# A change to a kernel

A Trainium2 kernel in raw Bass for eight cores. Each change is traced through the code before it is run; then its result is given, and at the end why.

## The inputs

From the reference program:

~~~python
kernel_name = 'mk_seq_preln_d1_jaxref_2048_b43df5'
~~~

The reference program's inputs, by name, type and shape, before any split over the cores:

~~~text
L0_attn_x: float32 [4, 4096, 2048]
L0_attn_Wq: float32 [2048, 2048]
L0_attn_bq: float32 [2048]
L0_attn_Wk: float32 [2048, 2048]
L0_attn_bk: float32 [2048]
L0_attn_Wv: float32 [2048, 2048]
L0_attn_bv: float32 [2048]
L0_attn_Wo: float32 [2048, 2048]
L0_attn_bo: float32 [2048]
L0_ffn_w_gate: float32 [8192, 2048]
L0_ffn_w_up: float32 [8192, 2048]
L0_ffn_w_down: float32 [2048, 8192]
~~~

## The kernel

This version passes the check below. Parts that the changes do not touch are left out, as marked.

~~~python
import numpy as np
from contextlib import ExitStack
import concourse.bass as bass
import concourse.mybir as mybir
from concourse.bass_utils import run_bass_kernel_spmd
F32 = mybir.dt.float32
BF16 = mybir.dt.bfloat16
FP8 = mybir.dt.float8e4
I32 = mybir.dt.int32
AF = mybir.ActivationFunctionType
ALU = mybir.AluOpType
AX = mybir.AxisListType
D = 2048
S = 4096
NH = 16
DH = 128
DF = 8192
OWN = 2048
NIC = D // 128
NW_OWN = OWN // 512
NW_KV = S // 512
NKB = S // 128
TWO_PI = 2.0 * np.pi
CH = float(np.round(TWO_PI * 2 ** 11) * 2.0 ** -11)
CM = float(np.round((TWO_PI - CH) * 2 ** 25) * 2.0 ** -25)
CL = float(np.round((TWO_PI - CH - CM) * 2 ** 39) * 2.0 ** -39)
CR = float(np.float32(TWO_PI - CH - CM - CL))
IH = float(np.float32(1.0 / TWO_PI))
IL = float(np.float32(1.0 / TWO_PI - IH))
PH = float(np.float32(np.pi / 2))
PM2 = float(np.float32(np.pi / 2 - PH))
PL2 = float(np.float32(np.pi / 2 - PH - PM2))
PIM = float(np.nextafter(np.float32(np.pi), np.float32(0.0)))
MAGIC = float(3 * 2 ** 51)
RND = float(3 * 2 ** 22)
SCALE = float(np.float32(1.0 / np.sqrt(128.0)))
class _RInst:
    __slots__ = ("incs",)
    def __init__(self):
        self.incs = []
    def then_inc(self, sem, val=1):
        self.incs.append((sem, val))
        return self
class Rec:
    FUSE = ("tensor_tensor", "tensor_scalar", "scalar_tensor_tensor", "tensor_copy",
            "tensor_reduce", "reciprocal", "memset", "activation")
    def __init__(self, name):
        self.name = name
        self.ops = []
        self.seen = {}
    def _op(self, meth, *a, **k):
        inst = _RInst()
        self.ops.append((meth, a, k, inst))
        return inst
    def __getattr__(self, meth):
        if meth.startswith("_") or meth in ("name", "ops", "seen", "replay"):
            raise AttributeError(meth)
        return lambda *a, **k: self._op(meth, *a, **k)
# ... lines 59 to 78 left out
    def __init__(self, h, name):
        self.h = h
        self.name = name
        self.v = 0
    def inc(self, inst, n=1):
        inst.then_inc(self.h, n)
        self.v += n
        return self.v
def build_program(upto=99):
    nc = bass.Bass("TRN2", target_bir_lowering=False)
    d_xkv = nc.dram_tensor("xkv", [S, D], F32, kind="ExternalInput")
    d_WqT = nc.dram_tensor("WqT", [D, D], F32, kind="ExternalInput")
    d_WkT = nc.dram_tensor("WkT", [D, D], F32, kind="ExternalInput")
    d_WvT = nc.dram_tensor("WvT", [D, D], F32, kind="ExternalInput")
    d_WoT = nc.dram_tensor("WoT", [D, D], F32, kind="ExternalInput")
    d_bqT = nc.dram_tensor("bqT", [128, NH], F32, kind="ExternalInput")
    d_bkT = nc.dram_tensor("bkT", [128, NH], F32, kind="ExternalInput")
    d_bqS = nc.dram_tensor("bqS", [128, NH], F32, kind="ExternalInput")
    d_bkS = nc.dram_tensor("bkS", [128, NH], F32, kind="ExternalInput")
    d_bvb = nc.dram_tensor("bvb", [128, D], F32, kind="ExternalInput")
    d_bob = nc.dram_tensor("bob", [128, D], F32, kind="ExternalInput")
    d_wgT = nc.dram_tensor("wgT", [D, DF], F32, kind="ExternalInput")
    d_wuT = nc.dram_tensor("wuT", [D, DF], F32, kind="ExternalInput")
    d_wdT = nc.dram_tensor("wdT", [DF, D], F32, kind="ExternalInput")
    d_qpos = nc.dram_tensor("qpos", [1, OWN], F32, kind="ExternalInput")
    d_pos = nc.dram_tensor("pos", [1, NKB + 128], F32, kind="ExternalInput")
    d_kpos = nc.dram_tensor("kpos", [128, NKB], F32, kind="ExternalInput")
    d_jcol = nc.dram_tensor("jcol", [128, 1], F32, kind="ExternalInput")
    d_sgn = nc.dram_tensor("sgn", [128, 1], F32, kind="ExternalInput")
    d_ident = nc.dram_tensor("ident", [128, 128], F32, kind="ExternalInput")
    d_out = nc.dram_tensor("out", [OWN, D], F32, kind="ExternalOutput")
    d_xlnkv = nc.dram_tensor("xlnkv", [S, D], BF16)
    d_qT = nc.dram_tensor("qTd", [D, OWN], BF16)
    d_kT = nc.dram_tensor("kTd", [D, S], BF16)
    d_v = nc.dram_tensor("vd", [NH, 128, NKB, 128], BF16)
    d_x1 = nc.dram_tensor("x1d", [OWN, D], F32)
    d_xint = nc.dram_tensor("xintd", [OWN, D], BF16)
    d_h = nc.dram_tensor("hd", [NW_OWN, DF // 512, 128, 2048], F32)
    d_wdt = nc.dram_tensor("wdtd", [4, 8, 128, 4096], FP8)
    Y = Rec("sync")
    T = Rec("tensor")
    V = Rec("vector")
    Sc = Rec("scalar")
    G = Rec("gpsimd")
    RECS = [Y, T, V, Sc, G]
    st = ExitStack()
    sems = []
    def mksem(name):
        s = Sem(st.enter_context(nc.semaphore(name)), name)
        sems.append(s)
        return s
    sT = mksem("sT")
    sV = mksem("sV")
    sS = mksem("sS")
    sG = mksem("sG")
    dm = {n: mksem("d_" + n) for n in
          ["misc", "x0", "x1", "xt0", "xt1", "w0", "st0", "st1", "q0", "q1",
           "kv0", "kv1", "c0", "c1", "h0", "h1", "o0", "o1", "p0", "p1",
           "g0", "g1", "u0", "u1", "dd0", "dd1", "wr0", "wr1", "wr2", "tn0",
           "tn1", "wa0", "wa1", "wb0", "wb1", "gx0", "gx1", "gs0", "gs1", "gi",
           "W0", "W1", "W2", "xl0", "xl1", "xl2", "ls0", "ls1", "bv", "bv1", "vs0", "vs1",
           "r0", "r1", "r2"] + [f"t{w}" for w in range(8)]}
    def wait(rec, *toks):
        for sem, val in toks:
            if val > rec.seen.get(sem.name, 0):
                rec.seen[sem.name] = val
                rec.wait_ge(sem.h, val)
    def barrier_all():
        for r in RECS:
            wait(r, *[(s, s.v) for s in sems])
    sb = lambda name, shape, dt: st.enter_context(nc.sbuf_tensor(name, shape, dt))
    g_ones_row = sb("g_ones_row", [1, 128], F32)
    g_ones_col = sb("g_ones_col", [128, 1], F32)
    g_ident = sb("g_ident", [128, 128], BF16)
    g_sxinv = sb("g_sxinv", [128, NW_OWN * 4], F32)
    g_rec127 = sb("g_rec127", [128, 1], F32)
    g_hamax = sb("g_hamax", [128, NW_OWN * 4], F32)
    wstats = {}
    for mi in range(3):
        wstats[mi] = (sb(f"p4a_swn{mi}", [128, 1], F32),
                      sb(f"p4a_tau{mi}", [128, 1], F32),
                      sb(f"p4a_ntau{mi}", [128, 1], F32))
    pA = st.enter_context(ExitStack())
    sbA = lambda name, shape, dt: pA.enter_context(nc.sbuf_tensor(name, shape, dt))
# ... lines 163 to 166 left out
    sb01 = lambda name, shape, dt: p01.enter_context(nc.sbuf_tensor(name, shape, dt))
# ... lines 168 to 179 left out
    big = [st.enter_context(nc.psum_tensor(f"big{i}", [128, 1024], F32)) for i in range(2)]
    pb = [big[i // 2][:, (i % 2) * 512:(i % 2 + 1) * 512] for i in range(4)]
    pb += [st.enter_context(nc.psum_tensor(f"pb{i}", [128, 512], F32))[:] for i in (4, 5)]
    prel = [(sT, 0)] * 8
    def vop(meth, *a, **k):
        wait(V, (sV, sV.v))
        return sV.inc(getattr(V, meth)(*a, **k))
    def sop(meth, *a, **k):
        wait(Sc, (sS, sS.v))
        return sS.inc(getattr(Sc, meth)(*a, **k))
    def gop(meth, *a, **k):
        wait(G, (sG, sG.v))
        return sG.inc(getattr(G, meth)(*a, **k))
    def top(meth, *a, **k):
        return sT.inc(getattr(T, meth)(*a, **k))
    gop("memset", g_ones_row[:], 1.0)
    gop("memset", g_ones_col[:], 1.0)
    gop("memset", g_onesb[:], 1.0)
    gop("memset", g_sel[:], 0.0)
    gop("memset", g_sel[:, 15:16], 1.0)
    gop("memset", g_Bd[:], 0.0)
    gop("memset", g_c10k[:], 10000.0)
    gop("memset", g_c127[:], 127.0)
    gop("memset", g_sxinv[:], 0.0)
    memtok = (sG, sG.v)
    with ExitStack() as p1:
        sb1 = lambda name, shape, dt: p1.enter_context(nc.sbuf_tensor(name, shape, dt))
        banks = pb + [p1.enter_context(nc.psum_tensor(f"p1b{i}", [128, 512], F32))[:]
                      for i in (6, 7)]
        xT = [sb1(f"p1_xT{w}", [128, NIC * 512], BF16) for w in range(NW_KV)]
        W0f, W1f, W2f = [sb1(f"p1_W{i}", [128, 4096], F32) for i in range(3)]
        R1 = sb1("p1_R1", [128, 6144], F32)
        bvt = sb1("p1_bv", [128, 512], F32)
        vo = [sb1(f"p1_vo{i}", [128, 512], BF16) for i in range(2)]
        lnS = sb1("p1_lnS", [128, 3 * 32], F32)
        wcol = sb1("p1_wcol", [128, 64], F32)
        wtot = sb1("p1_wtot", [128, 6], F32)
        wa_tot = sb1("p1_watot", [1, 1], F32)
        wat = [R1[:, 4096 + i * 1024:5120 + i * 1024] for i in range(2)]
        posr = W0f[0:1, 1792:1952]
        qposr = vo[0][0:1, 0:256].bitcast(F32)
        xsem = [dm["xl0"], dm["xl1"], dm["xl2"]]
        x7 = xT[7][:].bitcast(F32)
        xb = [R1[:, 0:2048], R1[:, 2048:4096], x7[:, 0:2048]]
        lnb = [R1[:, 4096:5120].bitcast(BF16), x7[:, 2048:3072].bitcast(BF16)]
        NEARLY = 24
        xslot = [b % 3 if b < NEARLY else b % 2 for b in range(NKB)]
        lslot = [b % 2 if b < NEARLY else 0 for b in range(NKB)]
        def x_load(b):
            xsem[xslot[b]].inc(Sc.dma_start(xb[xslot[b]], d_xkv.ap()[b * 128:(b + 1) * 128, :]),
                               16)
        def x_load_after(b):
            later = [c for c in range(b + 1, NKB) if xslot[c] == xslot[b]]
            if later:
                x_load(later[0])
        for b in range(3):
            x_load(b)
        for ap_d, t_s in [(d_jcol, g_jcol), (d_sgn, g_sgn), (d_bqT, g_bqT), (d_bkT, g_bkT),
                          (d_bqS, g_bqS), (d_bkS, g_bkS), (d_kpos, g_kpos)]:
            dm["misc"].inc(Y.dma_start(t_s[:], ap_d.ap()), 16)
        dm["misc"].inc(Y.dma_start(qposr, d_qpos.ap()[0:1, 0:128]), 16)
        bvsem = {0: dm["bv"], 1: dm["bv1"]}
        bvbuf = {0: R1[:, 5120:5632], 1: R1[:, 5632:6144], 2: bvt[:], 3: bvt[:]}
        def bv_load(g, *frees):
            wait(Y, *frees)
            bvsem[g % 2].inc(Y.dma_start(bvbuf[g], d_bvb.ap()[:, g * 512:(g + 1) * 512]), 16)
            return (bvsem[g % 2], bvsem[g % 2].v)
        bvtok = {g: bv_load(g) for g in range(2)}
        bvtok[2] = bv_load(2)
        misctok = (dm["misc"], dm["misc"].v)
        wld = [dm["W0"], dm["W1"], dm["W2"]]
        wtok = {}
        KQ = [(k, g) for k in ("k", "q") for g in range(8)]
        WV = [W0f, W1f, W2f, W1f]
        WSRC = {"v": d_WvT, "k": d_WkT, "q": d_WqT}
        wbuf = {("v", g): WV[g][:].bitcast(BF16) for g in range(4)}
        wsm = {("v", g): wld[(0, 1, 2, 1)[g]] for g in range(4)}
        for j, u in enumerate(KQ):
            o = ((j + 1) % 2) * 2048
            wbuf[u] = W0f[:, o:o + 2048].bitcast(BF16)
            wsm[u] = (wld[0], wld[2])[j % 2]
        def W_load(u, *frees):
            wait(G, *frees)
            cw = 512 if u[0] == "v" else 256
            for part in range(4):
                src = WSRC[u[0]].ap()[part * 512:(part + 1) * 512,
                                      u[1] * cw:(u[1] + 1) * cw].rearrange(
                    "(c p) o -> p c o", p=128)
                dst = wbuf[u][:, part * 4 * cw:(part + 1) * 4 * cw].rearrange(
                    "p (c o) -> p c o", c=4)
                wsm[u].inc(G.dma_start(dst, src), 16)
            wtok[u] = (wsm[u], wsm[u].v)
        W_load(("v", 0))
        W_load(("v", 1))
        dm["w0"].inc(G.dma_start(g_ident[:], d_ident.ap()), 16)
        identtok = (dm["w0"], dm["w0"].v)
        W_load(("v", 2))
        wait(V, memtok)
        vop("reciprocal", g_c127[:], g_c127[:])
        wait(T, (sV, sV.v), memtok)
        top("matmul", banks[7][:, 0:1], g_ones_row[:], g_c127[:], start=True, stop=True)
        wait(T, misctok)
        top("matmul", banks[6][:, 0:128], g_ones_row[:], qposr, start=True, stop=True)
        wait(V, (sT, sT.v), misctok)
        vop("tensor_copy", g_rec127[:], banks[7][:, 0:1])
        vop("tensor_scalar", g_mask2[:, 0:128], banks[6][:, 0:128], g_kpos[:, 0:1], None,
            ALU.is_ge)
        vop("tensor_scalar", g_mask2[:, 128:256], banks[6][:, 0:128], g_kpos[:, 4:5], None,
            ALU.is_ge)
        bankfree = {i: (sV, sV.v) for i in range(8)}
        lsem = [dm["ls0"], dm["ls1"]]
        lfree = [None, None]
        lntok = {}
        def ln_stats(b):
            sl = xslot[b]
            st3 = lnS[:, (b % 3) * 32:(b % 3 + 1) * 32]
            wait(V, (xsem[sl], xsem[sl].v))
            for i in range(4):
                sV.inc(V.bn_stats(st3[:, i * 6:(i + 1) * 6], xb[sl][:, i * 512:(i + 1) * 512]))
            vop("bn_aggr", st3[:, 24:26], st3[:, 0:24])
            vop("tensor_scalar", st3[:, 26:27], st3[:, 25:26], 1e-5, None, ALU.add)
            wait(Sc, (sV, sV.v))
            sop("activation", st3[:, 27:28], st3[:, 26:27], AF.Ln)
            sop("activation", st3[:, 28:29], st3[:, 27:28], AF.Exp, bias=0.0, scale=-0.5)
            return (sS, sS.v)
        def ln_norm(b, rtok):
            sl = xslot[b]
            so = lslot[b]
            st3 = lnS[:, (b % 3) * 32:(b % 3 + 1) * 32]
            wait(V, rtok)
            vop("scalar_tensor_tensor", st3[:, 29:30], st3[:, 24:25], -1.0, st3[:, 28:29],
                ALU.mult, ALU.mult)
            wait(Sc, (sV, sV.v))
            if lfree[so]:
                wait(Sc, lfree[so])
            sop("activation", lnb[so], xb[sl], AF.Identity, bias=st3[:, 29:30],
                scale=st3[:, 28:29])
            wait(Sc, (sS, sS.v))
            lsem[so].inc(Sc.dma_start(d_xlnkv.ap()[b * 128:(b + 1) * 128, :], lnb[so]), 16)
            lfree[so] = lntok[b] = (lsem[so], lsem[so].v)
            x_load_after(b)
        xttok = {}
        def xT_load(w):
            wait(Y, *[lntok[b] for b in range(4 * w, 4 * w + 4)])
            for ic in range(NIC):
                dm[f"t{w}"].inc(Y.dma_start(
                    xT[w][:, ic * 512:(ic + 1) * 512],
                    d_xlnkv.ap()[w * 512:(w + 1) * 512, ic * 128:(ic + 1) * 128],
                    transpose=True), 16)
            xttok[w] = (dm[f"t{w}"], dm[f"t{w}"].v)
        vsem = [dm["vs0"], dm["vs1"]]
        vfree = [None, None]
        nbank = [0]
        nvo = [0]
        vlast = {}
        def v_unit(b, g):
            w = b // 4
            bk = nbank[0] % 7
            nbank[0] += 1
            wb = wbuf[("v", g)]
            wait(T, wtok[("v", g)], xttok[w], bankfree[bk])
            for ic in range(NIC):
                m = T.matmul(banks[bk], xT[w][:, ic * 512 + (b % 4) * 128:
                                              ic * 512 + (b % 4 + 1) * 128],
                             wb[:, ic * 512:(ic + 1) * 512],
                             start=(ic == 0), stop=(ic == NIC - 1))
            sT.inc(m)
            vlast[g] = (sT, sT.v)
            e = nvo[0] % 2
            nvo[0] += 1
            wait(V, (sT, sT.v), bvtok[g])
            if vfree[e]:
                wait(V, vfree[e])
            sV.inc(V.tensor_tensor(vo[e][:], banks[bk], bvbuf[g], ALU.add))
            bankfree[bk] = (sV, sV.v)
            wait(Y, (sV, sV.v))
            vsem[e].inc(Y.dma_start(
                d_v.ap()[g * 4:(g + 1) * 4, :, b, :].rearrange("h p d -> p h d"),
                vo[e][:].rearrange("p (h d) -> p h d", h=4)), 16)
            vfree[e] = (vsem[e], vsem[e].v)
        VLAG = 8
        for b in range(NKB + VLAG):
            if b < NKB:
                rt = ln_stats(b)
            if b >= VLAG:
                for g in range(2):
                    v_unit(b - VLAG, g)
            if b < NKB:
                ln_norm(b, rt)
                if b % 4 == 3:
                    xT_load(b // 4)
        lnend = (sS, sS.v)
        W_load(("v", 3), vlast[1])
        W_load(("k", 0), vlast[0])
        items = []
        for mi, (wd, Rr, Cc) in enumerate([(d_wgT, D, DF), (d_wuT, D, DF), (d_wdT, DF, D)]):
            for ti in range(Rr // 128):
                for c in range(Cc // 1024):
                    items.append((mi, wd.ap()[ti * 128:(ti + 1) * 128, c * 1024:(c + 1) * 1024]))
        wsem = [dm["wb0"], dm["wb1"]]
        wfree = [(sV, sV.v)] * 2
        wi = [0]
        wpend = []
        def wa_load():
            k = wi[0]
            if k >= len(items):
                return
            wi[0] += 1
            sl = k % 2
            wait(Y, wfree[sl])
            wsem[sl].inc(Y.dma_start(wat[sl], items[k][1]), 16)
            wpend.append((k, (wsem[sl], wsem[sl].v)))
        def wa_reduce():
            if not wpend:
                return
            k, tok = wpend.pop(0)
            sl = k % 2
            j = k % 64
            if sl == 0:
                wait(V, tok, *([wcoltok[0]] if j == 0 and k else []))
                sV.inc(V.tensor_reduce(wcol[:, j // 2:j // 2 + 1], wat[sl], AX.X, ALU.add,
                                       apply_absolute_value=True))
                wfree[sl] = (sV, sV.v)
            else:
                wait(Sc, tok, *([wcoltok[0]] if j == 1 and k > 1 else []))
                sS.inc(Sc.activation(wat[sl], wat[sl], AF.Abs,
                                     accum_out=wcol[:, 32 + j // 2:33 + j // 2]))
                wfree[sl] = (sS, sS.v)
            if j == 63:
                wait(V, (sS, sS.v), (sV, sV.v))
                vop("tensor_reduce", wtot[:, k // 64:k // 64 + 1], wcol[:], AX.X, ALU.add)
                wcoltok[0] = (sV, sV.v)
            wa_load()
        wcoltok = [None]
        wa_n = [0]
        def wa_step():
            n = (wa_n[0] + 1) * 3 // 2 - wa_n[0] * 3 // 2
            wa_n[0] += 1
            for _ in range(n):
                wa_reduce()
        wa_load()
        wa_load()
        tt = [W0f[:, i * 320:(i + 1) * 320] for i in range(4)]
        tsm = W0f[:, 1280:1344]
        ttab = W0f[:, 1344:1664]
        tbase = W0f[:, 1664:1792]
        wait(Y, vlast[0])
        dm["misc"].inc(Y.dma_start(posr, d_pos.ap()), 16)
        postok = (dm["misc"], dm["misc"].v)
        hi, lo, w1, w2 = tt
        NT = NKB + 128
        def tables():
# ... lines 432 to 435 left out
            vop("tensor_scalar", tsm[0:1, 1:2], tsm[0:1, 0:1], -1.0 / 64.0, None, ALU.mult)
            bk = nbank[0] % 7
            nbank[0] += 1
            wait(T, (sV, sV.v), bankfree[bk], postok)
            top("matmul", banks[bk][:, 0:1], g_ones_row[:], tsm[0:1, 1:2], start=True, stop=True)
            top("matmul", banks[bk][:, 128:128 + NT], g_ones_row[:], posr, start=True,
# ... lines 442 to 484 left out
        def table_block(b, which):
            sinP, cosP = ttab[:, NKB:NT], ttab[:, NT + NKB:2 * NT]
            tab, c0 = (Ctab, 0) if which == 0 else (Stab, 64)
            out = tab[:, b * 128:(b + 1) * 128]
            vop("tensor_scalar", out, cosP, tbase[:, c0 + b:c0 + b + 1], None, ALU.mult)
            vop("scalar_tensor_tensor", out, sinP, tbase[:, c0 + 32 + b:c0 + 33 + b], out,
                ALU.mult, ALU.add)
# ... lines 492 to 544 left out
        def square():
            i, kind, h, w, nw, rtok, dtok = sqq.pop(0)
            e3 = i % 3
            wait(Sc, rtok, sqfree[e3])
            sS.inc(Sc.activation(sq[e3], ro[e3], AF.Square))
            rofree[e3] = [dtok, (sS, sS.v)]
            normq.append((i, kind, h, w, nw, (sS, sS.v)))
        def norm():
            i, kind, h, w, nw, stok = normq.pop(0)
            e3 = i % 3
            wait(T, stok)
            if w == 0:
                wait(T, pNfree[0])
            top("matmul", pN[0:16, :], g_sel[:, 15 - w:31 - w], sq[e3],
                start=(w == 0), stop=(w == nw - 1))
            sqfree[e3] = (sT, sT.v)
            if w == nw - 1:
                wait(V, (sT, sT.v))
                nm = nmk if kind == "k" else nmq
                vop("tensor_reduce", nm[0:16, h:h + 1], pN[0:16, :], AX.X, ALU.max)
                pNfree[0] = (sV, sV.v)
# ... lines 566 to 569 left out
        for gi, u in enumerate(KQ):
# ... lines 571 to 575 left out
            for hh in range(2):
                h = g * 2 + hh
                for w in range(nw):
                    xw = w if kind == "k" else 2 * w
                    bk = nbank[0] % 7
                    nbank[0] += 1
                    wait(T, wtok[u], bankfree[bk])
                    for ic in range(NIC):
                        m = T.matmul(banks[bk], wb[:, ic * 256 + hh * 128:
# ... lines 585 to 603 left out
            wlast[gi] = (sT, sT.v)
        while ropeq:
            rope_tail()
        while sqq:
            square()
        while normq:
            norm()
        while wpend:
            wa_reduce()
        for mi, (Rr, Cc) in enumerate([(D, DF), (D, DF), (DF, D)]):
            b_swn, b_tau, b_ntau = wstats[mi]
            wait(V, (sS, sS.v))
            vop("tensor_tensor", wtot[:, 2 * mi:2 * mi + 1], wtot[:, 2 * mi:2 * mi + 1],
                wtot[:, 2 * mi + 1:2 * mi + 2], ALU.add)
            wait(T, (sV, sV.v), bankfree[mi])
            top("matmul", banks[mi][0:1, 0:1], wtot[:, 2 * mi:2 * mi + 1], g_ones_col[:],
                start=True, stop=True)
            wait(V, (sT, sT.v))
            vop("tensor_scalar", wa_tot[:], banks[mi][0:1, 0:1], 1.0 / (Rr * Cc), 1e-5,
                ALU.mult, ALU.max)
            wait(T, (sV, sV.v))
            top("matmul", banks[mi][:, 0:1], g_ones_row[:], wa_tot[:], start=True, stop=True)
            wait(V, (sT, sT.v))
            vop("tensor_scalar", b_swn[:], banks[mi][:, 0:1], -1.0, None, ALU.mult)
            vop("tensor_scalar", b_tau[:], banks[mi][:, 0:1], 0.5, None, ALU.mult)
            vop("tensor_scalar", b_ntau[:], banks[mi][:, 0:1], -0.5, None, ALU.mult)
        identf = R1[:, 4096:4224]
        wait(V, identtok, *wfree)
        vop("tensor_copy", identf, g_ident[:])
        wait(T, (sV, sV.v), *[bankfree[b] for b in (3, 4)])
        for j, nm in enumerate((nmk, nmq)):
            sT.inc(T.transpose(banks[3 + j][:, 0:128], nm, identf))
            wait(V, (sT, sT.v))
            vop("tensor_reduce", g_nB[0:16, j:j + 1], banks[3 + j][0:16, 0:16], AX.X, ALU.max)
        wait(Sc, (sV, sV.v))
        sop("activation", g_nB[0:16, 0:2], g_nB[0:16, 0:2], AF.Ln)
        wait(V, (sS, sS.v))
        vop("tensor_tensor", g_nB[0:16, 2:3], g_nB[0:16, 0:1], g_nB[0:16, 1:2], ALU.add)
        wait(Sc, (sV, sV.v))
        sop("activation", g_nB[0:16, 3:4], g_nB[0:16, 2:3], AF.Exp, bias=0.0, scale=0.5)
        wait(V, (sS, sS.v))
        vop("tensor_scalar", g_Bd[0:16, :], g_ident[0:16, 0:16], g_nB[0:16, 3:4], -SCALE,
            ALU.mult, ALU.mult)
        wait(T, (sV, sV.v), bankfree[5])
        top("matmul", banks[5][:, 0:NH], ones128, g_Bd[:], start=True, stop=True)
        wait(V, (sT, sT.v))
# ... lines 650 to 654 left out
    NTB = OWN // 128
    with ExitStack() as p2:
        sb2 = lambda name, shape, dt: p2.enter_context(nc.sbuf_tensor(name, shape, dt))
        pb67 = [p2.enter_context(nc.psum_tensor(f"p2b{i}", [128, 512], F32)) for i in (6, 7)]
        psum_s, psum_o = pb67
        ctxp = [pb[4], pb[5]]
        Wosb = sb2("p2_Wo", [128, NIC * D], BF16)
        NKV = 3
        qTb = [sb2(f"p2_qT{i}", [128, 512], BF16) for i in range(NKV)]
        kTb = [sb2(f"p2_kT{i}", [128, S], BF16) for i in range(NKV)]
        vb = [sb2(f"p2_v{i}", [128, S], BF16) for i in range(NKV)]
        NEB = 4
        LAG = 3
        Eb = [sb2(f"p2_E{i}", [128, 1024], BF16) for i in range(NEB)]
        rinv = [sb2(f"p2_rinv{i}", [128, 512], F32) for i in range(2)]
        ctxT = [sb2(f"p2_ctxT{i}", [128, NH * 512], BF16) for i in range(2)]
        xres = [sb2(f"p2_xr{i}", [128, D], F32) for i in range(2)]
        x1b = [sb2(f"p2_x1{i}", [128, D], F32) for i in range(2)]
        xib = sb2("p2_xi", [128, D], BF16)
        bst = sb2("p2_bst", [128, 24], F32)
        bag = [sb2(f"p2_bag{i}", [128, 2], F32) for i in range(2)]
        rs = [sb2(f"p2_rs{i}", [128, 1], F32) for i in range(2)]
        cw = [sb2(f"p2_cw{i}", [128, 1], F32) for i in range(6)]
        g_bob = sb2("p2_bob", [128, D], F32)
        dm["misc"].inc(Y.dma_start(g_bob[:], d_bob.ap()), 16)
        bobtok = (dm["misc"], dm["misc"].v)
        wsem = dm["w0"]
        for part in range(4):
            rows = d_WoT.ap()[part * 512:(part + 1) * 512, :].rearrange(
                "(c p) o -> p c o", p=128)
            dst3 = Wosb[:, part * 4 * D:(part + 1) * 4 * D].rearrange(
                "p (c o) -> p c o", c=4)
            wsem.inc(G.dma_start(dst3, rows), 16)
# ... lines 688 to 691 left out
        def load_head(n):
            if n >= len(heads):
                return
            t, h = heads[n]
            sl = n % NKV
            if hfree[sl]:
                wait(Y, hfree[sl])
            W = 1024 * (t + 1)
            hsem[sl].inc(Y.dma_start(qTb[sl][:], d_qT.ap()[h * 128:(h + 1) * 128,
                                                           t * 512:(t + 1) * 512]), 16)
            hsem[sl].inc(Y.dma_start(kTb[sl][:, :W], d_kT.ap()[h * 128:(h + 1) * 128, :W]), 16)
            hsem[sl].inc(Y.dma_start(
                vb[sl][:, :W], d_v.ap()[h].rearrange("p k d -> p (k d)")[:, :W]), 16)
            htok.append((hsem[sl], hsem[sl].v))
        load_head(0)
        load_head(1)
        load_head(2)
        def pairs_of(t):
            diag = [(8 * t + j, 8 * t + 4 + j, j * 128) for j in range(4)]
            return diag + [(2 * i, 2 * i + 1, None) for i in range(4 * t)]
        scfree = [(sS, 0), (sS, 0)]
        Efree = [None] * NEB
        sumfree = [(sS, 0)]
        ctxfree = [(sV, 0), (sV, 0)]
        ctxTfree = [None, None]
        ctxdone = {}
# ... lines 718 to 726 left out
        def xr_load(tb):
# ... lines 728 to 734 left out
            def add_bo():
                wait(V, tok, bobtok)
                xrtok[tb] = (sV, vop("tensor_tensor", xres[sl][:], xres[sl][:], g_bob[:],
                                     ALU.add))
            return add_bo
        def ln2(tb):
# ... lines 741 to 745 left out
            def store_x1():
                wait(G, (sV, sV.v))
                x1sem[sl].inc(G.dma_start(d_x1.ap()[tb * 128:(tb + 1) * 128, :], x1[:]), 16)
            def stats(i):
                def f():
                    if i == 0:
                        store_x1()
                    vop("bn_stats", bst[:, i * 6:(i + 1) * 6], x1[:, i * 512:(i + 1) * 512])
                return f
            def aggr():
                vop("bn_aggr", bag[sl][:], bst[:])
                vop("tensor_scalar", rs[sl][:], var, 1e-5, None, ALU.add)
                wait(Sc, (sV, sV.v))
                sop("activation", rs[sl][:], rs[sl][:], AF.Ln)
                sop("activation", rs[sl][:], rs[sl][:], AF.Exp, bias=0.0, scale=-0.5)
            def fmax():
                vop("tensor_reduce", mx, x1[:], AX.X, ALU.max)
            def fmin():
                vop("tensor_reduce", mn, x1[:], AX.X, ALU.min)
            def cols():
                vop("tensor_tensor", a, mx, mean, ALU.subtract)
                vop("tensor_tensor", b, mean, mn, ALU.subtract)
                vop("tensor_tensor", a, a, b, ALU.max)
                wait(V, (sS, sS.v))
                vop("tensor_tensor", a, a, rs[sl][:], ALU.mult)
                vop("tensor_scalar", a, a, 1e-5, None, ALU.max)
                vop("tensor_scalar", g_sxinv[:, tb:tb + 1], a, g_rec127[:], None, ALU.mult)
                vop("reciprocal", b, g_sxinv[:, tb:tb + 1])
                vop("tensor_tensor", s6, rs[sl][:], b, ALU.mult)
                vop("tensor_tensor", s7, mean, s6, ALU.mult)
                vop("tensor_scalar", s7, s7, -1.0, None, ALU.mult)
            def scale():
                wait(V, (x1sem[sl], x1sem[sl].v))
                vop("tensor_scalar", x1[:], x1[:], s6, s7, ALU.mult, ALU.add)
            def rnd():
                wait(V, *xifree)
                vop("tensor_scalar", xib[:], x1[:], RND, -RND, ALU.add, ALU.add)
                x1free[sl] = [(sV, sV.v)]
                wait(G, (sV, sV.v))
                xisem.inc(G.dma_start(d_xint.ap()[tb * 128:(tb + 1) * 128, :], xib[:]), 16)
                xifree[:] = [(xisem, xisem.v)]
            return [stats(0), stats(1), stats(2), stats(3), aggr, fmax, fmin, cols, scale, rnd]
        def wo_group(w, g, bank):
            tbl, dmc = g // 4, g % 4
            tb = w * 4 + tbl
            def mm(c):
                def f():
                    if c == 0:
                        wait(T, (wsem, wsem.v), ctxdone[(w, NH - 1)])
                        if bank in wofree:
                            wait(T, wofree[bank])
                    m = T.matmul(WOB[bank],
                                 ctxT[w % 2][:, c * 512 + tbl * 128:c * 512 + (tbl + 1) * 128],
# ... lines 799 to 806 left out
            def evac():
                if tb not in xrtok:
                    pend.pop(tb)()
                wait(V, (sT, sT.v), xrtok[tb], *(x1free[tb % 2] if dmc == 0 else []))
                vop("tensor_tensor", x1b[tb % 2][:, dmc * 512:(dmc + 1) * 512], WOB[bank],
                    xres[tb % 2][:, dmc * 512:(dmc + 1) * 512], ALU.add)
# ... lines 813 to 820 left out
        WOB = {0: psum_o[:], 1: pb[0], 2: pb[1], 3: pb[2], 4: pb[3]}
# ... lines 822 to 830 left out
        def consume(g):
            n, t, h, i, np_, (ka, kb, c0) = steps[g]
            sl = n % NKV
            e = g % NEB
            cx = ctxp[n % 2]
            wait(T, done[g])
            if i == 0:
                wait(T, ctxfree[n % 2])
            for half, kk in enumerate((ka, kb)):
                lo = c0 or 0
                T.matmul(cx[:, lo:512], vb[sl][:, kk * 128:(kk + 1) * 128],
                         Eb[e][:, half * 512 + lo:(half + 1) * 512],
                         start=(i == 0 and half == 0), stop=(i == np_ - 1 and half == 1))
            if i == 0:
                wait(T, sumfree[0])
            for half in range(2):
                lo = c0 or 0
                m = T.matmul(psum_s[:, lo:512], g_onesb[:],
                             Eb[e][:, half * 512 + lo:(half + 1) * 512],
                             start=(i == 0 and half == 0), stop=(i == np_ - 1 and half == 1))
            sT.inc(m)
            Efree[e] = (sT, sT.v)
            if i == np_ - 1:
                hfree[sl] = (sT, sT.v)
                epi.append((n, t, h, (sT, sT.v)))
        def epilogue():
            n, t, h, tok = epi.pop(0)
            r = rinv[n % 2]
            wait(Sc, tok)
            wait(Sc, ctxfree[n % 2])
            sop("activation", r[:], psum_s[:], AF.Identity)
            sumfree[0] = (sS, sS.v)
            wait(V, (sS, sS.v))
            vop("reciprocal", r[:], r[:])
            if h == 0 and ctxTfree[t % 2]:
                wait(V, ctxTfree[t % 2])
            vop("tensor_tensor", ctxT[t % 2][:, h * 512:(h + 1) * 512], ctxp[n % 2], r[:],
                ALU.mult)
            ctxfree[n % 2] = ctxdone[(t, h)] = (sV, sV.v)
            load_head(n + NKV)
        for g in range(len(steps) + LAG):
            if g < len(steps):
# ... lines 873 to 895 left out
                dst = Eb[e][:].rearrange("p (b q) -> p b q", b=2)[:, :, lo:512]
                sop("activation", dst, src, AF.Exp, bias=g_negB[:, h:h + 1], scale=SCALE)
                scfree[g % 2] = (sS, sS.v)
                etok = (sS, sS.v)
                if c0 is not None:
# ... lines 901 to 904 left out
                    etok = (sV, sV.v)
                done.append(etok)
                for _ in range(fillrate):
                    if fillq:
                        fillq.pop(0)()
            if g >= LAG:
                consume(g - LAG)
            if epi:
                epilogue()
            if vq and (g >= len(steps) or steps[g][5][2] is None):
                vq.pop(0)()
        while vq:
            vq.pop(0)()
        wofree.update({b: scfree[0] for b in (1, 2)})
        wofree.update({b: scfree[1] for b in (3, 4)})
        for g in range(16):
            for f in wo_group(3, g, g % 5):
                f()
            if g % 4 == 3:
                while vq:
                    vq.pop(0)()
        barrier_all()
    pA.close()
    if upto == 4:
        return nc, st, RECS
    swn_g, tau_g, ntau_g = wstats[0]
    swn_u, tau_u, ntau_u = wstats[1]
    swn_d, tau_d, ntau_d = wstats[2]
    NFW = DF // 512
    NTOK = OWN // 128
    with ExitStack() as p4:
        sb4 = lambda name, shape, dt: p4.enter_context(nc.sbuf_tensor(name, shape, dt))
        pbx = pb + [p4.enter_context(nc.psum_tensor(f"p4b{i}", [128, 512], F32))
# ... lines 938 to 948 left out
        vop("tensor_scalar", colu[:], g_sxinv[:, :NTOK], swn_u[:], None, ALU.mult)
        def row_of(col, bank, frees):
            for b in range(4):
                d = diag[b % 2]
                vop("tensor_scalar", d[:], identf[:], col[:, b:b + 1], None, ALU.mult)
                wait(T, (sV, sV.v), (sG, sG.v), *(frees if b == 0 else []))
                top("matmul", pbx[bank][:, b * 128:(b + 1) * 128], ones128[:], d[:],
                    start=True, stop=True)
                wait(V, (sT, sT.v))
            return (sT, sT.v)
        with ExitStack() as p4f:
            sbf = lambda name, shape, dt: p4f.enter_context(nc.sbuf_tensor(name, shape, dt))
# ... lines 961 to 983 left out
            job = [0]
            def w_load(src, k):
                sl = k % 3
                if wlfree[sl]:
                    wait(Y, wlfree[sl])
                wlsem[sl].inc(Y.dma_start(wfb[sl][:].rearrange("p (c o) -> p c o", c=src.shape[1])
                                          if len(src.shape) == 3 else wfb[sl][:], src), 16)
                return (wlsem[sl], wlsem[sl].v)
            def tern_a(k, ltok, tau):
                wait(V, ltok, (sV, sV.v))
                vop("tensor_scalar", wpb[:], wfb[k % 3][:], tau[:], None, ALU.is_gt)
            def tern_b(k, out, ntau, free):
                if free:
                    wait(V, free)
                vop("scalar_tensor_tensor", out, wfb[k % 3][:], ntau[:], wpb[:],
                    ALU.is_lt, ALU.subtract, saturate=False)
                wlfree[k % 3] = (sV, sV.v)
# ... lines 1001 to 1017 left out
            def feed_load():
                if queue:
                    k = job[0]
                    job[0] += 1
                    j = queue.pop(0)
                    loaded.append((k, j, w_load(j[0], k)))
            stripefree = [None, None]
            def tern_first():
                k, (src, out, tau, ntau, ti), ltok = loaded[0]
                tern_a(k, ltok, tau)
# ... lines 1028 to 1060 left out
            def row_max():
                e, w, tok = late.pop(0)
                ha = hacc[:, w * 512:(w + 1) * 512]
                wait(V, tok, accfree[w])
                sV.inc(V.tensor_tensor(ha, ha, abb[e][:], ALU.max))
                abfree[e] = accfree[w] = (sV, sV.v)
            for fw in range(NFW):
# ... lines 1068 to 1072 left out
                for fs in range(4):
                    for w in range(NW_OWN):
                        i = n[0]
                        n[0] += 1
                        bg, bu = i % 4, 4 + i % 4
                        wait(T, xtok[w], sttok[fw], bankfree[bg])
                        for ic in range(NIC):
                            mm = T.matmul(pbx[bg][:],
# ... lines 1081 to 1084 left out
                        gtok = (sT, sT.inc(mm))
                        wait(T, bankfree[bu])
                        for ic in range(NIC):
                            mm = T.matmul(pbx[bu][:],
# ... lines 1089 to 1114 left out
                        hs.inc(Y.dma_start(d_h.ap()[w, fw, :, fs * 512:(fs + 1) * 512],
                                           h[:]), 16)
                        wait(Sc, htok, *(abfree[e:e + 1] if i > 1 else []))
                        sS.inc(Sc.activation(abb[e][:], h[:], AF.Abs))
                        hfree[i % 3] = [(hs, hs.v), (sS, sS.v)]
# ... lines 1120 to 1126 left out
        sbd = lambda name, shape, dt: p4.enter_context(nc.sbuf_tensor(name, shape, dt))
# ... lines 1128 to 1157 left out
        lsem = [dm["h0"], dm["h1"], dm["dd0"]]
        lfree = [None] * 3
        qtok = {}
        downdone = {}
        QG = [(w, g) for w in range(NW_OWN) for g in range(16)]
        ql = []
        def q_load(k):
            if k >= len(QG):
                return
            w, g = QG[k]
            sl = k % 3
            if lfree[sl]:
                wait(Y, lfree[sl])
            lsem[sl].inc(Y.dma_start(hst[sl][:], d_h.ap()[w, g]), 16)
            ql.append((lsem[sl], lsem[sl].v))
# ... lines 1173 to 1189 left out
        def wd_load(k):
            if k >= len(wq):
                return
            w, dmc, c = wq[k]
            sl = k % 3
            if wdfree2[sl]:
                wait(Y, wdfree2[sl])
            wdsem[sl].inc(Y.dma_start(wds[sl][:], d_wdt.ap()[dmc, c]), 16)
            wl.append((wdsem[sl], wdsem[sl].v))
# ... lines 1199 to 1264 left out
def _finalize(nc, st, RECS):
    with nc.Block() as block:
        block.sync(lambda e: RECS[0].replay(e))
        block.tensor(lambda e: RECS[1].replay(e))
        block.vector(lambda e: RECS[2].replay(e))
        block.scalar(lambda e: RECS[3].replay(e))
        block.gpsimd(lambda e: RECS[4].replay(e))
    st.close()
    return nc
def build(upto=99):
    nc, st, RECS = build_program(upto)
    return _finalize(nc, st, RECS)
def own_index(par):
    return np.concatenate([np.arange(128 * g, 128 * (g + 1)) for g in range(par, NKB, 2)])
def kv_index(par):
    blocks = []
    for t in range(NW_OWN):
        for q in (par, 1 - par):
            blocks += [8 * t + 2 * j + q for j in range(4)]
    return np.concatenate([np.arange(128 * g, 128 * (g + 1)) for g in blocks])
def host_inputs(inputs):
# ... lines 1286 to 1291 left out
    bk = np.asarray(inputs["L0_attn_bk"], np.float32)
    bv = np.asarray(inputs["L0_attn_bv"], np.float32)
# ... lines 1294 to 1297 left out
    half = np.concatenate([np.arange(0, 128, 2), np.arange(1, 128, 2)])
# ... lines 1299 to 1313 left out
    jcol = np.tile(np.arange(64, dtype=np.float32), 2).reshape(128, 1)
# ... lines 1315 to 1331 left out
def kernel(**inputs):
    in_maps = host_inputs(inputs)
    nc = build()
    res = run_bass_kernel_spmd(nc, in_maps, core_ids=list(range(8)))
    out = np.empty((4, S, D), np.float32)
    for c in range(8):
        b, par = c // 2, c % 2
        out[b, own_index(par)] = np.asarray(res.results[c]["out"])
    return out
~~~

## The check

Each version is built for the chip and then run in the instruction-level simulator with its race detector on. The run must end, and the outputs must be finite and agree with the reference within bounds. A version can fail by a data race, a semaphore race, a deadlock, NaN or inf, wrong values, a read of memory that it has not written, or a refusal by the build. The simulator fills memory that was never written with NaN and refuses most reads of bytes that still belong to an earlier tile.

## Change 1, to the kernel above

~~~diff
--- before.py
+++ after.py
@@ -202,6 +202,18 @@
     gop("memset", g_c127[:], 127.0)
     gop("memset", g_sxinv[:], 0.0)
     memtok = (sG, sG.v)
+    def mean_of(mi, col, bank, free, tot):
+        b_swn, b_tau, b_ntau = wstats[mi]
+        wait(T, (sV, sV.v), free)
+        top("matmul", bank[0:1, 0:1], col, g_ones_col[:], start=True, stop=True)
+        wait(V, (sT, sT.v))
+        vop("tensor_scalar", tot[:], bank[0:1, 0:1], 1.0 / (D * DF), 1e-5, ALU.mult, ALU.max)
+        wait(T, (sV, sV.v))
+        top("matmul", bank[:, 0:1], g_ones_row[:], tot[:], start=True, stop=True)
+        wait(V, (sT, sT.v))
+        vop("tensor_scalar", b_swn[:], bank[:, 0:1], -1.0, None, ALU.mult)
+        vop("tensor_scalar", b_tau[:], bank[:, 0:1], 0.5, None, ALU.mult)
+        vop("tensor_scalar", b_ntau[:], bank[:, 0:1], -0.5, None, ALU.mult)
     with ExitStack() as p1:
         sb1 = lambda name, shape, dt: p1.enter_context(nc.sbuf_tensor(name, shape, dt))
         banks = pb + [p1.enter_context(nc.psum_tensor(f"p1b{i}", [128, 512], F32))[:]
@@ -269,11 +281,10 @@
                     "p (c o) -> p c o", c=4)
                 wsm[u].inc(G.dma_start(dst, src), 16)
             wtok[u] = (wsm[u], wsm[u].v)
+        dm["w0"].inc(G.dma_start(g_ident[:], d_ident.ap()), 16)
+        identtok = (dm["w0"], dm["w0"].v)
         W_load(("v", 0))
         W_load(("v", 1))
-        dm["w0"].inc(G.dma_start(g_ident[:], d_ident.ap()), 16)
-        identtok = (dm["w0"], dm["w0"].v)
-        W_load(("v", 2))
         wait(V, memtok)
         vop("reciprocal", g_c127[:], g_c127[:])
         wait(T, (sV, sV.v), memtok)
@@ -287,9 +298,10 @@
         vop("tensor_scalar", g_mask2[:, 128:256], banks[6][:, 0:128], g_kpos[:, 4:5], None,
             ALU.is_ge)
         bankfree = {i: (sV, sV.v) for i in range(8)}
-        lsem = [dm["ls0"], dm["ls1"]]
         lfree = [None, None]
         lntok = {}
+        tbank = [banks[6].bitcast(BF16), banks[7].bitcast(BF16)]
+        tfree = [bankfree[6], bankfree[7]]
         def ln_stats(b):
             sl = xslot[b]
             st3 = lnS[:, (b % 3) * 32:(b % 3 + 1) * 32]
@@ -314,19 +326,36 @@
                 wait(Sc, lfree[so])
             sop("activation", lnb[so], xb[sl], AF.Identity, bias=st3[:, 29:30],
                 scale=st3[:, 28:29])
-            wait(Sc, (sS, sS.v))
-            lsem[so].inc(Sc.dma_start(d_xlnkv.ap()[b * 128:(b + 1) * 128, :], lnb[so]), 16)
-            lfree[so] = lntok[b] = (lsem[so], lsem[so].v)
+            lntok[b] = (sS, sS.v)
+            wait(Sc, lntok[b])
             x_load_after(b)
         xttok = {}
-        def xT_load(w):
-            wait(Y, *[lntok[b] for b in range(4 * w, 4 * w + 4)])
-            for ic in range(NIC):
-                dm[f"t{w}"].inc(Y.dma_start(
-                    xT[w][:, ic * 512:(ic + 1) * 512],
-                    d_xlnkv.ap()[w * 512:(w + 1) * 512, ic * 128:(ic + 1) * 128],
-                    transpose=True), 16)
-            xttok[w] = (dm[f"t{w}"], dm[f"t{w}"].v)
+        def turn(b):
+            so = lslot[b]
+            x3 = xT[b // 4][:].rearrange("p (c t) -> p c t", c=NIC)
+            toks = []
+            wait(T, lntok[b], identtok)
+            for half in range(2):
+                wait(T, tfree[half])
+                for j in range(8):
+                    m = T.transpose(tbank[half][:, j * 128:(j + 1) * 128],
+                                    lnb[so][:, (half * 8 + j) * 128:(half * 8 + j + 1) * 128],
+                                    g_ident[:])
+                sT.inc(m)
+                dst = x3[:, half * 8:half * 8 + 8, (b % 4) * 128:(b % 4 + 1) * 128]
+                src = tbank[half].rearrange("p (c t) -> p c t", c=8)
+                if half == 0:
+                    wait(Sc, (sT, sT.v), *x7free[b // 4])
+                    sS.inc(Sc.activation(dst, src, AF.Identity))
+                    toks.append((sS, sS.v))
+                else:
+                    wait(V, (sT, sT.v), *x7free[b // 4])
+                    sV.inc(V.tensor_copy(dst, src))
+                    toks.append((sV, sV.v))
+                tfree[half] = toks[-1]
+            lfree[so] = (sT, sT.v)
+            xttok[b] = toks
+        x7free = {w: [] for w in range(NW_KV)}
         vsem = [dm["vs0"], dm["vs1"]]
         vfree = [None, None]
         nbank = [0]
@@ -334,10 +363,10 @@
         vlast = {}
         def v_unit(b, g):
             w = b // 4
-            bk = nbank[0] % 7
+            bk = nbank[0] % (6 if g < 2 else 7)
             nbank[0] += 1
             wb = wbuf[("v", g)]
-            wait(T, wtok[("v", g)], xttok[w], bankfree[bk])
+            wait(T, wtok[("v", g)], *xttok[b], bankfree[bk])
             for ic in range(NIC):
                 m = T.matmul(banks[bk], xT[w][:, ic * 512 + (b % 4) * 128:
                                               ic * 512 + (b % 4 + 1) * 128],
@@ -357,22 +386,25 @@
                 d_v.ap()[g * 4:(g + 1) * 4, :, b, :].rearrange("h p d -> p h d"),
                 vo[e][:].rearrange("p (h d) -> p h d", h=4)), 16)
             vfree[e] = (vsem[e], vsem[e].v)
-        VLAG = 8
-        for b in range(NKB + VLAG):
+        for b in range(NKB + 2):
             if b < NKB:
                 rt = ln_stats(b)
-            if b >= VLAG:
+                ln_norm(b, rt)
+                if b == NKB - 5:
+                    x7free[7] = [(sS, sS.v), (sV, sV.v)]
+            if 1 <= b <= NKB:
+                turn(b - 1)
+            if b >= 2:
                 for g in range(2):
-                    v_unit(b - VLAG, g)
-            if b < NKB:
-                ln_norm(b, rt)
-                if b % 4 == 3:
-                    xT_load(b // 4)
+                    v_unit(b - 2, g)
+            if b == 10:
+                W_load(("v", 2), (sT, sT.v))
+        bankfree[6], bankfree[7] = tfree
         lnend = (sS, sS.v)
         W_load(("v", 3), vlast[1])
         W_load(("k", 0), vlast[0])
         items = []
-        for mi, (wd, Rr, Cc) in enumerate([(d_wgT, D, DF), (d_wuT, D, DF), (d_wdT, DF, D)]):
+        for mi, (wd, Rr, Cc) in enumerate([(d_wgT, D, DF), (d_wuT, D, DF)]):
             for ti in range(Rr // 128):
                 for c in range(Cc // 1024):
                     items.append((mi, wd.ap()[ti * 128:(ti + 1) * 128, c * 1024:(c + 1) * 1024]))
@@ -411,12 +443,8 @@
                 wcoltok[0] = (sV, sV.v)
             wa_load()
         wcoltok = [None]
-        wa_n = [0]
         def wa_step():
-            n = (wa_n[0] + 1) * 3 // 2 - wa_n[0] * 3 // 2
-            wa_n[0] += 1
-            for _ in range(n):
-                wa_reduce()
+            wa_reduce()
         wa_load()
         wa_load()
         tt = [W0f[:, i * 320:(i + 1) * 320] for i in range(4)]
@@ -610,23 +638,11 @@
             norm()
         while wpend:
             wa_reduce()
-        for mi, (Rr, Cc) in enumerate([(D, DF), (D, DF), (DF, D)]):
-            b_swn, b_tau, b_ntau = wstats[mi]
-            wait(V, (sS, sS.v))
+        wait(V, (sS, sS.v))
+        for mi in range(2):
             vop("tensor_tensor", wtot[:, 2 * mi:2 * mi + 1], wtot[:, 2 * mi:2 * mi + 1],
                 wtot[:, 2 * mi + 1:2 * mi + 2], ALU.add)
-            wait(T, (sV, sV.v), bankfree[mi])
-            top("matmul", banks[mi][0:1, 0:1], wtot[:, 2 * mi:2 * mi + 1], g_ones_col[:],
-                start=True, stop=True)
-            wait(V, (sT, sT.v))
-            vop("tensor_scalar", wa_tot[:], banks[mi][0:1, 0:1], 1.0 / (Rr * Cc), 1e-5,
-                ALU.mult, ALU.max)
-            wait(T, (sV, sV.v))
-            top("matmul", banks[mi][:, 0:1], g_ones_row[:], wa_tot[:], start=True, stop=True)
-            wait(V, (sT, sT.v))
-            vop("tensor_scalar", b_swn[:], banks[mi][:, 0:1], -1.0, None, ALU.mult)
-            vop("tensor_scalar", b_tau[:], banks[mi][:, 0:1], 0.5, None, ALU.mult)
-            vop("tensor_scalar", b_ntau[:], banks[mi][:, 0:1], -0.5, None, ALU.mult)
+            mean_of(mi, wtot[:, 2 * mi:2 * mi + 1], banks[mi], bankfree[mi], wa_tot)
         identf = R1[:, 4096:4224]
         wait(V, identtok, *wfree)
         vop("tensor_copy", identf, g_ident[:])
@@ -678,6 +694,34 @@
         g_bob = sb2("p2_bob", [128, D], F32)
         dm["misc"].inc(Y.dma_start(g_bob[:], d_bob.ap()), 16)
         bobtok = (dm["misc"], dm["misc"].v)
+        WP = 512
+        wat = [sb2(f"p2_wa{i}", [128, WP], F32) for i in range(2)]
+        wcol = sb2("p2_wcol", [128, DF * D // (128 * WP)], F32)
+        wtot = sb2("p2_wtot", [128, 1], F32)
+        wone = sb2("p2_wone", [1, 1], F32)
+        wasem = [dm["wb0"], dm["wb1"]]
+        wafree = [None, None]
+        waq = [(ti, c) for ti in range(DF // 128) for c in range(D // WP)]
+        wapend = []
+        wan = [0]
+        def wa_load():
+            if waq:
+                ti, c = waq.pop(0)
+                sl = wan[0] % 2
+                if wafree[sl]:
+                    wait(Y, wafree[sl])
+                wasem[sl].inc(Y.dma_start(wat[sl][:], d_wdT.ap()[ti * 128:(ti + 1) * 128,
+                                                                 c * WP:(c + 1) * WP]), 16)
+                wapend.append((wan[0], (wasem[sl], wasem[sl].v)))
+                wan[0] += 1
+        def wa_reduce():
+            if wapend:
+                k, tok = wapend.pop(0)
+                wait(V, tok)
+                sV.inc(V.tensor_reduce(wcol[:, k:k + 1], wat[k % 2][:], AX.X, ALU.add,
+                                       apply_absolute_value=True))
+                wafree[k % 2] = (sV, sV.v)
+                wa_load()
         wsem = dm["w0"]
         for part in range(4):
             rows = d_WoT.ap()[part * 512:(part + 1) * 512, :].rearrange(
@@ -706,6 +750,8 @@
         load_head(0)
         load_head(1)
         load_head(2)
+        wa_load()
+        wa_load()
         def pairs_of(t):
             diag = [(8 * t + j, 8 * t + 4 + j, j * 128) for j in range(4)]
             return diag + [(2 * i, 2 * i + 1, None) for i in range(4 * t)]
@@ -911,10 +957,16 @@
                 consume(g - LAG)
             if epi:
                 epilogue()
+            if g * 2 // 5 != (g + 1) * 2 // 5:
+                wa_reduce()
             if vq and (g >= len(steps) or steps[g][5][2] is None):
                 vq.pop(0)()
         while vq:
             vq.pop(0)()
+        while wapend:
+            wa_reduce()
+        vop("tensor_reduce", wtot[:], wcol[:], AX.X, ALU.add)
+        mean_of(2, wtot[:], psum_s, sumfree[0], wone)
         wofree.update({b: scfree[0] for b in (1, 2)})
         wofree.update({b: scfree[1] for b in (3, 4)})
         for g in range(16):
~~~

### Trace

1. The hunks, in order.
 - `mean_of` is added: two matmuls and four Vector ops on a given bank.
 - The `g_ident` load moves ahead of the weight loads, and `W_load(("v", 2))` moves later.
 - `tbank`/`tfree` view banks 6 and 7 as bf16, and `lsem` goes.
 - `ln_norm` no longer stores to `d_xlnkv`; its token is now a Scalar count.
 - `turn` replaces `xT_load`: PE transposes of `lnb`, evacuated by Scalar (bank 6) and Vector (bank 7) into `xT`. `x7free` is added.
 - `v_unit` takes banks modulo 6 for g < 2 and waits on `xttok[b]`.
 - The LN loop now runs to `NKB + 2`.
 - Phase 1 drops the wdT statistics: `items` shrinks, `wa_step` does one reduce, and the final loop covers mi 0 and 1.
 - Phase 2 adds `p2_wa0`, `p2_wa1`, `p2_wcol`, `p2_wtot`, `p2_wone`, loads on wb0/wb1, reduces per step, and `mean_of(2, ..., psum_s, ...)`.

2. Operand legality of `turn`. The input, `g_ident` and the bank view are all bf16; each half writes 8 × 128 = 1024 bf16, which is 2048 bytes or one bank. Runs are even and contiguous, and transposes overwrite rather than accumulate. The evacuations read bf16 from PSUM and write SBUF, which both engines may do. `g_ident` is cast by a gpsimd DMA and `identtok` is waited for. Legal.

3. Can banks 6 and 7 collide? T waits `tfree[half]` before writing. Scalar touches only bank 6, Vector only bank 7, each after `wait(..., (sT, sT.v), ...)`. `v_unit` uses banks 0 to 5, since `6 if g < 2`. The early mask reads of bank 6 are covered by the initial `tfree`. `bankfree[6], bankfree[7] = tfree` hands both on afterwards. Closed.

4. Does `xT[7]` get overwritten while it still holds `xb[2]` or `lnb[1]`? The last block with xslot 2 is 23, and the last with lslot 1 is 23. `turn(28)` runs at b = 29 and is the first write of `xT[7]`. `x7free[7]` is set at b = 27, after `ln_stats(23)` and `ln_norm(23)`. The transposes of `turn(23)` precede those of `turn(28)` on T, whose matmuls complete in order, and `sT` is waited for. Closed.

5. Is `lnb` protected across the slots? First trips: `ln_norm(0)` writes slot 0 and `ln_norm(1)` slot 1, then `turn(0)` sets `lfree[0]`. `ln_norm(2)` waits for that. Middle trip b = 12: `ln_norm(12)` waits for `turn(10)`, recorded at b = 11. Good while slots alternate.

6. What happens after `lslot = ... if b < NEARLY else 0`? At b = 24 `ln_norm(24)` writes `lnb[0]`, then `turn(23)` is recorded. At b = 25 `ln_norm(25)` comes first. It waits `lfree[0]`, which is still the count from `turn(22)`, and writes `lnb[0]`. Only then is `turn(24)` recorded, reading `lnb[0]` under `wait(T, lntok[24], identtok)`.

 Nothing holds the Scalar write for block 25 until PE has read block 24. The Vector counts that Scalar waits on come from statistics of block 25 and at most from `turn(23)` and the v units before it. So PE read and Scalar write of one buffer are unordered, and the same holds for blocks 26 to 31. This is a real data race if the program gets as far as running.

7. Weight loads: `("v", 2)` goes to W2f, untouched until then; `("v", 3)` into W1f waits `vlast[1]`. The first `wa_load` writes R1 from column 4096 after `wfree` = the latest `sV`, which follows the last v unit and so `turn(31)`. Closed.

8. Phase 2 counts. `waq` holds 64 × 4 = 256 pieces; `wcol` has 8192 × 2048 / (128 × 512) = 256 columns. Steps: 16 × (4 + 8 + 12 + 16) = 640, plus LAG = 643 trips, giving 643 × 2 // 5 = 257 calls. All columns are written, and `while wapend` drains any rest. Slots wait on `wafree`. `mean_of(2, ...)` waits `sumfree[0]` before writing `psum_s`. Closed.

9. Does phase 2 still fit? In bytes per partition, the old buffers:
 - Wo 65536, qT 3072, kT 24576, v 24576: 117760.
 - E 8192, rinv 4096, ctxT 32768: 162816.
 - xr 16384, x1 16384, xi 4096, bob 8192: 207872.
 - bst 96, bag 16, rs 8, cw 24: 208016.

 The new ones are 2 × 2048 + 1024 + 4 + 4 = 5128, making 213144.

 Live globals printed: ones_row 512, ones_col 4, ident 256, sxinv 64, rec127 4, hamax 64, wstats 36, in all 940. The total is at least 214084, before the unprinted pA tensors still used here (`g_onesb`, `g_negB`, `g_mask2`).

10. What is the limit? The Trainium skill's SBUF page gives 224 KiB active less 16 KiB of descriptor scratch, about 208 KiB. Before the change the printed sum was 208956, which leaves about 4 KiB for the hidden small ones; now it is over by at least 1092 bytes.

 Does the passing phase 1 contradict that limit? Its `sb1` buffers: 131072 + 49152 + 24576 + 2048 + 2048 + 384 + 256 + 24 + 4 = 209564, plus 940 = 210504, under the limit with small constants. `Ctab` and `Stab` are defined in unprinted lines. The printed sum is therefore consistent with about 208 KiB, though it does not prove it.

11. Weighing. Two faults stand. The `lnb[0]` overwrite at block 25 is certain in the code but needs a running program. The phase 2 allocations exceed the usable partition and are met earlier, while `build_program` enters `sb2`, so the forecast is a refusal for space. If the builder's limit were larger than 208 KiB, the data race on `lnb[0]` would be the first failure instead.

Verdict before the run: the build refuses it (chance of passing: 3 in 100).

### Result

The version was refused by the build.

~~~text
AssertionError: ran out of SBUF while allocating tensor p2_wa1 (dt.float32[128, 512]); need 2048B, have 416B (base=228928, top=229344)
  line 1386, in kernel: nc = build()
  line 1327, in build: nc, st, RECS = build_program(upto)
  line 698, in build_program: wat = [sb2(f"p2_wa{i}", [128, WP], F32) for i in range(2)]
  line 673, in <lambda>: sb2 = lambda name, shape, dt: p2.enter_context(nc.sbuf_tensor(name, shape, dt))
~~~

## Trying a fix

Steps 9 and 10 found the space fault. The message refines it: top is 229344, and `p2_wa1` needs 2048 bytes where 416 remain, so 2464 were free before `p2_wa0`; the new buffers ask for 5128. Step 6 found the second fault, `ln_norm(25)` overwriting `lnb[0]` before `turn(24)` is recorded. Both are mended.

~~~diff
--- before.py
+++ after.py
@@ -390,9 +390,10 @@
             if b < NKB:
                 rt = ln_stats(b)
+            if 1 <= b <= NKB:
+                turn(b - 1)
+            if b < NKB:
                 ln_norm(b, rt)
                 if b == NKB - 5:
                     x7free[7] = [(sS, sS.v), (sV, sV.v)]
-            if 1 <= b <= NKB:
-                turn(b - 1)
             if b >= 2:
                 for g in range(2):
@@ -695,8 +696,8 @@
         dm["misc"].inc(Y.dma_start(g_bob[:], d_bob.ap()), 16)
         bobtok = (dm["misc"], dm["misc"].v)
-        WP = 512
+        WP = 256
         wat = [sb2(f"p2_wa{i}", [128, WP], F32) for i in range(2)]
-        wcol = sb2("p2_wcol", [128, DF * D // (128 * WP)], F32)
-        wtot = sb2("p2_wtot", [128, 1], F32)
+        wcol = sb2("p2_wcol", [128, 32], F32)
+        wtot = sb2("p2_wtot", [128, DF * D // (128 * WP * 32)], F32)
         wone = sb2("p2_wone", [1, 1], F32)
         wasem = [dm["wb0"], dm["wb1"]]
@@ -719,7 +720,10 @@
                 k, tok = wapend.pop(0)
                 wait(V, tok)
-                sV.inc(V.tensor_reduce(wcol[:, k:k + 1], wat[k % 2][:], AX.X, ALU.add,
-                                       apply_absolute_value=True))
+                j = k % 32
+                vop("tensor_reduce", wcol[:, j:j + 1], wat[k % 2][:], AX.X, ALU.add,
+                    apply_absolute_value=True)
                 wafree[k % 2] = (sV, sV.v)
+                if j == 31:
+                    vop("tensor_reduce", wtot[:, k // 32:k // 32 + 1], wcol[:], AX.X, ALU.add)
                 wa_load()
         wsem = dm["w0"]
@@ -958,5 +962,5 @@
             if epi:
                 epilogue()
-            if g * 2 // 5 != (g + 1) * 2 // 5:
+            if g * 4 // 5 != (g + 1) * 4 // 5:
                 wa_reduce()
             if vq and (g >= len(steps) or steps[g][5][2] is None):
@@ -966,6 +970,6 @@
         while wapend:
             wa_reduce()
-        vop("tensor_reduce", wtot[:], wcol[:], AX.X, ALU.add)
-        mean_of(2, wtot[:], psum_s, sumfree[0], wone)
+        vop("tensor_reduce", wcol[:, 0:1], wtot[:], AX.X, ALU.add)
+        mean_of(2, wcol[:, 0:1], psum_s, sumfree[0], wone)
         wofree.update({b: scfree[0] for b in (1, 2)})
         wofree.update({b: scfree[1] for b in (3, 4)})
~~~

The buffers now take 2048 + 128 + 64 + 4 = 2244 bytes, or 2272 with `p2_wone` padded to 32, below 2464. There are 512 pieces, 16 full folds and 514 calls; `vop` orders the reuse of `wcol`. With `turn(b - 1)` recorded first, `ln_norm(b)` waits for its transposes. The remaining risk is a later hidden allocation, or a fault in the unprinted lines that the refusal concealed. Chance of passing: 77 in 100.

The patched version failed with a semaphore race.

~~~text
SemaphoreRace: DVE (I-29476) waits for semaphore $152 d_bv >= 16, which can be met by SP (I-54) (incremented it to 16) and also by SP (I-56) (incremented it to 32): on hardware the wait may pass after either.
~~~

### A second try, on top of the first

The space fault is gone, and nothing is reported on `lnb`; a fault that the refusal hid now shows. The message names `d_bv`: `bv_load(0)` and `bv_load(2)` both use `bvsem[0]`, and SP issues both at the start without a wait between them. They raise it to 16 and 32. Vector's first `v_unit` for group 0 waits through `bvtok[0]` for 16 only. The second increment is ordered neither after that wait nor after the first increment, so it may fill the count. What set this off is the removal of `xT_load`: Vector formerly reached the wait behind later SP transposes, which likely ordered both increments before it. A repair can count both. Letting `bvtok[0]` be `bvtok[2]` does so with no semaphore that hidden lines might use. `d_bv1` has one early load, so group 1 needs nothing.

~~~diff
--- before.py
+++ after.py
@@ -259,4 +259,5 @@
         bvtok = {g: bv_load(g) for g in range(2)}
         bvtok[2] = bv_load(2)
+        bvtok[0] = bvtok[2]
         misctok = (dm["misc"], dm["misc"].v)
         wld = [dm["W0"], dm["W1"], dm["W2"]]
~~~

Group 0 now waits for 32, the total of both early loads, and no printed line adds a later load on `d_bv`, so no uncounted increment remains. Both loads are issued at the start and need no engine's progress, so the larger wait cannot deadlock. The load for group 3 is in unprinted lines and goes to `d_bv1`. The risk left is another ordering that the removed SP transposes supplied, or a later fault not yet reached. Chance of passing: 77 in 100.

The patched version passed the check.

The pass confirms that waiting for 32 orders both early loads before group 0's first use. It cures the race; the patched version was not run on a chip. It gives up starting group 0 before group 2's bias has landed. The first try halves the pieces to 256 columns, making 512 loads, and records `turn(b - 1)` ahead of `ln_norm(b, rt)` for every block, though only blocks from 25 share a slot with their predecessor. No run tested that reordering alone.

## Why change 1 failed

The allocator's capacity decides the refusal. Before the change phase 2 had no buffers for the weight statistics, and the wdT pieces were staged in phase 1, inside `R1`.

A second rule decides the race: an increment of a DMA that a wait does not count must be ordered before that wait, after it, or after the increments it counts. Before the change Tensor waited for `xttok[w]`, and so for SP transposes issued behind both bias loads, before Vector could reach its bias wait. The new `turn` takes `lnb` from SBUF, so no SP transfer issued behind the bias loads stands in that chain. The Trainium skill's DMA page gives the hazard: two DMAs in flight on one semaphore can fill each other's count, because each engine adds its own increment. Its account of the strongly ordered increment likely explains the earlier pass, since one lands only after the earlier writes of its engine; no run tested that.

On a chip. The build refuses this version, so no program exists and nothing reaches a chip.

The trace in hindsight. Steps 9 and 10 decided the forecast of a refusal. Their sums recount correctly: 208016 for the old phase 2 buffers, 5128 for the new ones, at least 1092 over. The limit of about 208 KiB came from the Trainium skill's SBUF page. The message does not show where allocation starts; the 17924 bytes between the printed sum of 208956 and 226880 would fit 16384 of scratch plus 1540 of hidden tensors and padding. The overrun of at least 1092 bytes did not count those left-out tensors; only step 10's check that the earlier version fits had to assume that they are small.

The `lnb[0]` overwrite of step 6 is real by the printed code, but no run reported it, since the first try mended it together with the space. The trace listed the removal of `xT_load` and followed its buffers, but did not ask which other waits its transfers had supported. The second message showed one on `d_bv`, so step 11's choice of the next failure was incomplete.

To carry over. When a change moves work and its staging buffers into another phase, add up that phase's live tensors in bytes per partition, the left-out ones and any reserved bytes included, against the allocator's top. When a double buffer falls back to one slot, check that the reader is recorded before the next writer takes its free token. When a change removes transfers, look for semaphores with two increments in flight whose waits were ordered only through them.
